# A change to a kernel

A Trainium2 kernel in Tile for eight cores. Each change is traced through the code before it is run; then its result is given, and at the end why.

## The inputs

From the reference program:

~~~python
kernel_name = 'mk_recurrent_d2_jaxref_r8_0e2e03'
~~~

The reference program's inputs, by name, type and shape, before any split over the cores:

~~~text
L0_attn_x: bfloat16 [32, 256, 128]
L0_attn_Wg_w: bfloat16 [128, 128]
L0_attn_Wg_b: bfloat16 [128]
L0_attn_Wr_w: bfloat16 [128, 128]
L0_attn_Wr_b: bfloat16 [128]
L0_attn_Wk_w: bfloat16 [128, 128]
L0_attn_Wk_b: bfloat16 [128]
L0_attn_Wv_w: bfloat16 [128, 128]
L0_attn_Wv_b: bfloat16 [128]
L0_attn_Wo_w: bfloat16 [128, 128]
L0_attn_Wo_b: bfloat16 [128]
L0_attn_mg: bfloat16 [128]
L0_attn_mr: bfloat16 [128]
L0_attn_mk: bfloat16 [128]
L0_attn_mv: bfloat16 [128]
L0_attn_w: bfloat16 [16, 8]
L0_attn_u: bfloat16 [16, 8]
L0_ffn_W1: bfloat16 [8, 128, 512]
L0_ffn_b1: bfloat16 [8, 512]
L0_ffn_W2: bfloat16 [8, 512, 128]
L0_ffn_b2: bfloat16 [8, 128]
L1_attn_Wqkv: bfloat16 [384, 128]
L1_attn_Wproj: bfloat16 [128, 128]
L1_attn_bproj: bfloat16 [128]
L1_ffn_gate_w: bfloat16 [8, 128]
L1_ffn_gate_b: bfloat16 [8]
L1_ffn_w1: bfloat16 [8, 128, 128]
L1_ffn_b1: bfloat16 [8, 128]
L1_ffn_w2: bfloat16 [8, 128, 128]
L1_ffn_b2: bfloat16 [8, 128]
L1_ffn_w3: bfloat16 [8, 128, 128]
L1_ffn_b3: bfloat16 [8, 128]
~~~

## The kernel

This version passes the check below. Lines that stand in the diff are not repeated here, as marked.

~~~python
import ml_dtypes
import numpy as np
from contextlib import ExitStack
import concourse.bass as bass
from concourse import mybir
A = mybir.AluOpType
F = mybir.ActivationFunctionType
X = mybir.AxisListType.X
BF = mybir.dt.bfloat16
F16 = mybir.dt.float16
F32 = mybir.dt.float32
# ... lines 12 to 19 stand in the diff
    ident = np.eye(128, dtype=np.float32)
    blk = np.kron(np.eye(16), np.ones((8, 8))).astype(np.float32) / 8.0
    z = np.zeros((128, 112), np.float32)
    z[np.arange(128), 48 + np.arange(128) // 8] = 1.0 / 8.0
# ... lines 24 to 30 stand in the diff
def kernel(tc, ins, outs):
    nc = tc.nc
    v, s, g, t, sy = nc.vector, nc.scalar, nc.gpsimd, nc.tensor, nc.sync
    c32 = nc.inline_tensor(_consts32(), name="consts_f32")
    c16 = nc.inline_tensor(_consts16(), name="consts_bf16")
    with ExitStack() as ctx:
        sb = ctx.enter_context(tc.sbuf_pool(name="sb", bufs=1))
        ck = ctx.enter_context(tc.sbuf_pool(name="ck", bufs=2))
        wk = ctx.enter_context(tc.sbuf_pool(name="wk", bufs=2))
        hp = ctx.enter_context(tc.sbuf_pool(name="hp", bufs=6))
        dr = ctx.enter_context(tc.tile_pool(name="dr", bufs=2, space=bass.MemoryType.DRAM))
        psh = ctx.enter_context(tc.psum_pool(name="psh", bufs=3))
        psy = ctx.enter_context(tc.psum_pool(name="psy", bufs=2))
        psm = ctx.enter_context(tc.psum_pool(name="psm", bufs=3))
        def pm(name="m"):
            return psm.tile([128, 512], F32, name=name, tag="m")
        def ph(name="h"):
# ... lines 48 to 117 stand in the diff
            v.tensor_scalar(out=ve[:], in0=var, scalar1=float(eps), scalar2=None, op0=A.add)
            sh = wk.tile([P, n], I32, name="sh", tag=tag + "sh")
            v.tensor_scalar(out=sh[:], in0=ve[:].bitcast(I32), scalar1=1, scalar2=None, op0=A.logical_shift_right)
            y = wk.tile([P, n], F32, name="y", tag=tag + "y")
            v.tensor_scalar(out=y[:].bitcast(I32), in0=sh[:], scalar1=-1.0, scalar2=float(0x5F3759DF), op0=A.mult, op1=A.add)
            a = wk.tile([P, n], F32, name="a", tag=tag + "a")
            for i in range(iters):
                v.tensor_tensor(out=a[:], in0=y[:], in1=y[:], op=A.mult)
# ... lines 126 to 146 stand in the diff
                t.transpose(p[:, i * 128:(i + 1) * 128], xn[:, i, :], identf)
            for b in range(2):
                o = xT[:, b, 1:257].rearrange("f (p i) -> f i p", i=4)
                i_ = p[:].rearrange("f (i b p) -> f b i p", i=4, b=2)[:, b]
                if b == 0:
                    s.activation(out=o, in_=i_, func=F.Copy)
                else:
# ... lines 154 to 191 stand in the diff
        for c in range(4):
# ... lines 193 to 209 stand in the diff
        decc = sb.tile([128, 2], F32, name="decc")
        s.activation(out=decc[:, 0:1], in_=rT[:, 10:11], func=F.Exp)
        s.activation(out=decc[:, 1:2], in_=decc[:, 0:1], func=F.Exp, scale=-1.0)
        v.tensor_scalar(out=dec[:], in0=dec[:], scalar1=decc[:, 1:2], scalar2=None, op0=A.mult)
        bsc = sb.tile([128, 3], F32, name="bsc")
        v.tensor_scalar(out=bsc[:, 0:1], in0=rT[:, 7:8], scalar1=0.5, scalar2=None, op0=A.mult)
        v.tensor_scalar(out=bsc[:, 1:2], in0=rT[:, 8:9], scalar1=0.25, scalar2=None, op0=A.mult)
        v.tensor_scalar(out=bsc[:, 2:3], in0=rT[:, 9:10], scalar1=0.5, scalar2=None, op0=A.mult)
        p = psm.tile([128, 1024], BF, name="tr2", tag="m")
        for n in range(6):
            t.transpose(p[:, n * 128:(n + 1) * 128], wnat[:, n, :], ident)
        wmix = sb.tile([128, 4, 2, 128], FR, name="wmix")
        for n in range(4):
            v.tensor_scalar(out=wmix[:, n, 0, :], in0=p[:, n * 128:(n + 1) * 128], scalar1=rT[:, n:n + 1], scalar2=None, op0=A.mult)
            s.activation(out=wmix[:, n, 1, :], in_=p[:, n * 128:(n + 1) * 128], func=F.Copy, scale=omm[:, n:n + 1])
        woT = sb.tile([128, 128], FR, name="woT")
# ... lines 226 to 238 stand in the diff
            vp = proj(1, c)
            kv = wk.tile([128, 512], F32, name="kv", tag="f", bufs=12)
            v.scalar_tensor_tensor(out=kv[:], in0=vp[:], scalar=rT[:, 5:6], in1=kf[:], op0=A.add, op1=A.mult)
            acc = wk.tile([128, 512], F32, name="acc", tag="f", bufs=12)
            v.tensor_tensor_scan(out=acc[:], data0=dec[:], data1=kv[:], initial=0.0, op0=A.mult, op1=A.add)
            v.scalar_tensor_tensor(out=acc[:], in0=kv[:], scalar=rT[:, 11:12], in1=acc[:], op0=A.mult, op1=A.add)
            rp = proj(2, c)
            rw = wk.tile([128, 512], FR, name="rw", tag="f", bufs=12)
            v.scalar_tensor_tensor(out=rw[:], in0=rp[:], scalar=rT[:, 6:7], in1=acc[:], op0=A.add, op1=A.mult)
            gp = proj(3, c)
            tg = wk.tile([128, 512], F32, name="tg", tag="f", bufs=12)
            s.activation(out=tg[:], in_=gp[:], func=F.Tanh, bias=bsc[:, 0:1], scale=0.5)
            cp = pm("cp")
            t.matmul(cp[:], lhsT=center, rhs=rw[:], start=True, stop=True)
            sq = wk.tile([128, 512], FR, name="sq", tag="f", bufs=12)
            s.activation(out=sq[:], in_=cp[:], func=F.Square)
            cent = wk.tile([128, 512], F32, name="cent", tag="f", bufs=12)
            v.scalar_tensor_tensor(out=cent[:], in0=tg[:], scalar=1.0, in1=cp[:], op0=A.add, op1=A.mult)
            vp = pm("varp")
            for q in range(4):
                t.matmul(vp[0:64, 0:128], lhsT=zsel[:, 48 - 16 * q:112 - 16 * q], rhs=sq[:, q * 128:(q + 1) * 128], start=q == 0, stop=q == 3)
            rstd = wk.tile([64, 128], FR, name="rstd")
            rsqrt(rstd[:], vp[0:64, 0:128], 128, 1e-5, 2, "gn")
            rp = pm("rsp")
            for q in range(4):
# ... lines 264 to 277 stand in the diff
            u = wk.tile([128, 512], F32, name="u", tag="f", bufs=12)
            v.scalar_tensor_tensor(out=u[:], in0=th[:], scalar=1.0, in1=yp[:], op0=A.add, op1=A.mult)
            G = wk.tile([128, 512], F32, name="G", tag="f", bufs=12)
            v.scalar_tensor_tensor(out=G[:], in0=sp[:], scalar=bias, in1=u[:], op0=A.add, op1=A.mult)
            p = pm("Gp")
            for i in range(4):
# ... lines 284 to 329 stand in the diff
            mx = wk.tile([128, 4], F32, name="mx", tag=tag + "mx")
            v.tensor_reduce(out=mx[:], in_=src[:], axis=X, op=A.max)
            eq = wk.tile([128, 4, 8], F32, name="eq", tag=tag + "eq")
            v.tensor_tensor(out=eq[:], in0=src[:], in1=bc(mx[:]), op=A.is_equal)
            v.tensor_tensor(out=eq[:], in0=eq[:], in1=riota[:], op=A.mult)
            ix = wk.tile([128, 4], F32, name="ix", tag=tag + "ix")
            v.tensor_reduce(out=ix[:], in_=eq[:], axis=X, op=A.max)
# ... lines 337 to 444 stand in the diff
                dst = outs[0][:, :, :].rearrange("(r b) n d -> r (b n) d", r=8)[:, 512 * c:512 * c + 512, :].rearrange("r (p i) d -> p r i d", i=4)
                for r in range(8):
                    dq[r % 2].dma_start(out=dst[:, r], in_=every[:, c, r, :].rearrange("p (i d) -> p i d", i=4))
~~~

## The check

Each version is built for the chip and then run in the instruction-level simulator with its race detector on. The run must end, and the outputs must be finite and agree with the reference within bounds. A version can fail by a data race, a semaphore race, a deadlock, NaN or inf, wrong values, a read of memory that it has not written, or a refusal by the build. The simulator fills memory that was never written with NaN and refuses most reads of bytes that still belong to an earlier tile. Tile gives a tile its slot at its first write; tiles of one tag take their slots in the order in which the code first writes them, while other ready work may be reordered; a deadlock over slots is found when the kernel is built.

## Change 1, to the kernel above

~~~diff
--- before.py
+++ after.py
@@ -12,8 +12,7 @@
 FR = mybir.dt.float32r
 I32 = mybir.dt.int32
 E = 8
-DVE_BLK = {(e, c) for e in range(E) for c in range(4) if c == 3 or (c == 1 and e % 2 == 0)}
-DVE_MASK = {(e, c) for e in range(E) for c in range(4) if c == 0}
+DVE_RELU = {(e, k) for e in range(E) for k in range(4) if k == 3 or (k == 1 and e % 2 == 0)}
 def input_shard_spec():
     return {"L0_attn_x": (("core_a", "core_b", "hbm"), None, None)}
 def _consts32():
@@ -24,7 +23,9 @@
     sel_t = np.zeros((128, 4, 128), np.float32)
     for q in range(4):
         sel_t[16 * q + np.arange(128) // 8, q, np.arange(128)] = 1.0
-    return np.concatenate([ident, ident - blk, z, sel_t.reshape(128, 512)], axis=1)
+    iota = np.tile(np.arange(8, dtype=np.float32), (128, 8))
+    sel = np.tile((np.eye(8, dtype=np.float32) - 0.5).reshape(1, 64), (128, 1))
+    return np.concatenate([ident, ident - blk, z, sel_t.reshape(128, 512), iota, 8 - iota, sel], axis=1)
 def _consts16():
     ident = np.eye(128, dtype=np.float32)
     return np.concatenate([ident, -ident], axis=1).astype(ml_dtypes.bfloat16)
@@ -48,70 +49,67 @@
             return psh.tile([128, 512], F32, name=name, tag="h")
         def py(name="y"):
             return psy.tile([128, 512], F32, name=name, tag="y")
+        dq = [sy, s]
         xs_ = []
         for c in range(2):
             xc = ck.tile([128, 4, 128], BF, name="x_sb")
-            [sy, s][c].dma_start(out=xc[:], in_=ins["L0_attn_x"][2 * c:2 * c + 2, :, :].rearrange("b n d -> (b n) d").rearrange("(p i) d -> p i d", i=4))
+            dq[c].dma_start(out=xc[:], in_=ins["L0_attn_x"][2 * c:2 * c + 2, :, :].rearrange("b n d -> (b n) d").rearrange("(p i) d -> p i d", i=4))
             xs_.append(xc)
-        k16 = sb.tile([128, 256], BF, name="k16")
-        sy.dma_start(out=k16[:], in_=c16[:, :])
-        ident, nident = k16[:, 0:128], k16[:, 128:256]
-        k32 = sb.tile([128, 880], FR, name="k32")
+        k32 = sb.tile([128, 1072], FR, name="k32")
         s.dma_start(out=k32[:].bitcast(F32), in_=c32[:, :])
         identf = k32[:, 0:128].bitcast(F32)
         center = k32[:, 128:256]
         zsel = k32[:, 256:368]
         selT = k32[0:64, 368:880].rearrange("p (q f) -> p q f", q=4)
+        iota8 = k32[:, 880:944].bitcast(F32).rearrange("p (a e) -> p a e", e=8)
+        riota = k32[:, 944:976].bitcast(F32).rearrange("p (a e) -> p a e", e=8)
+        halfsel = k32[:, 1008:1072].bitcast(F32).rearrange("p (a e) -> p a e", e=8)
+        W1 = sb.tile([128, E, 512], FR, name="W1")
+        for e in range(0, E, 2):
+            g.dma_start(out=W1[:, e:e + 2, :], in_=ins["L0_ffn_W1"][e:e + 2, :, :].rearrange("e d f -> d e f"))
+        k16 = sb.tile([128, 256], BF, name="k16")
+        sy.dma_start(out=k16[:], in_=c16[:, :])
+        ident, nident = k16[:, 0:128], k16[:, 128:256]
         wnat = sb.tile([128, 6, 128], BF, name="wnat")
-        dq = [sy, s]
-        for n, nm in enumerate(["L0_attn_Wk_w", "L0_attn_Wv_w", "L0_attn_Wr_w", "L0_attn_Wg_w", "L0_attn_Wo_w", "L1_attn_Wproj"]):
-            dq[n % 2].dma_start(out=wnat[:, n, :], in_=ins[nm][:, :])
+        wsrc = ["L0_attn_Wk_w", "L0_attn_Wv_w", "L0_attn_Wr_w", "L0_attn_Wg_w", "L0_attn_Wo_w", "L1_attn_Wproj"]
         rows = sb.tile([32, 128], BF, name="rows")
         rowsrc = ["L0_attn_mk", "L0_attn_mv", "L0_attn_mr", "L0_attn_mg", "L0_attn_Wk_b", "L0_attn_Wv_b", "L0_attn_Wr_b", "L0_attn_Wg_b", "L0_attn_Wo_b", "L1_attn_bproj"]
+        for n in range(4):
+            sy.dma_start(out=wnat[:, n, :], in_=ins[wsrc[n]][:, :])
         for n, nm in enumerate(rowsrc):
-            g.dma_start(out=rows[n:n + 1, :], in_=ins[nm][:].unsqueeze(0))
+            sy.dma_start(out=rows[n:n + 1, :], in_=ins[nm][:].unsqueeze(0))
         sy.dma_start(out=rows[10:11, :], in_=ins["L0_attn_w"][:, :].rearrange("h d -> (h d)").unsqueeze(0))
-        s.dma_start(out=rows[11:12, :], in_=ins["L0_attn_u"][:, :].rearrange("h d -> (h d)").unsqueeze(0))
+        sy.dma_start(out=rows[11:12, :], in_=ins["L0_attn_u"][:, :].rearrange("h d -> (h d)").unsqueeze(0))
         sy.dma_start(out=rows[12:20, :], in_=ins["L1_ffn_b1"][:, :])
-        s.dma_start(out=rows[20:28, :], in_=ins["L1_ffn_b2"][:, :])
+        sy.dma_start(out=rows[20:28, :], in_=ins["L1_ffn_b2"][:, :])
         NR = 28
         b1n = sb.tile([8, 512], BF, name="b1n")
         sy.dma_start(out=b1n[:], in_=ins["L0_ffn_b1"][:, :])
-        W1 = sb.tile([128, E, 512], FR, name="W1")
         W2 = sb.tile([128, E, 4, 128], BF, name="W2")
-        for e in range(E):
-            g.dma_start(out=W1[:, e, :], in_=ins["L0_ffn_W1"][e, :, :])
-            if e % 2 == 1:
-                sy.dma_start(out=W2[:, e - 1:e + 1, :, :], in_=ins["L0_ffn_W2"][e - 1:e + 1, :, :].rearrange("e (p c) d -> p e c d", c=4))
+        for e in range(0, E, 2):
+            sy.dma_start(out=W2[:, e:e + 2, :, :], in_=ins["L0_ffn_W2"][e:e + 2, :, :].rearrange("e (p c) d -> p e c d", c=4))
+        for n in range(4, 6):
+            sy.dma_start(out=wnat[:, n, :], in_=ins[wsrc[n]][:, :])
         b2r = sb.tile([8, 128], BF, name="b2r")
-        s.dma_start(out=b2r[:], in_=ins["L0_ffn_b2"][:, :])
+        sy.dma_start(out=b2r[:], in_=ins["L0_ffn_b2"][:, :])
         b3r = sb.tile([8, 128], BF, name="b3r")
-        s.dma_start(out=b3r[:], in_=ins["L1_ffn_b3"][:, :])
+        sy.dma_start(out=b3r[:], in_=ins["L1_ffn_b3"][:, :])
         gwn = sb.tile([8, 128], BF, name="gwn")
-        s.dma_start(out=gwn[:], in_=ins["L1_ffn_gate_w"][:, :])
+        sy.dma_start(out=gwn[:], in_=ins["L1_ffn_gate_w"][:, :])
         gb = sb.tile([1, 8], FR, name="gb")
-        g.dma_start(out=gb[:], in_=ins["L1_ffn_gate_b"][:].unsqueeze(0))
         wqkvn = sb.tile([128, 3, 128], BF, name="wqkvn")
-        s.dma_start(out=wqkvn[:], in_=ins["L1_attn_Wqkv"][:, :].rearrange("(a p) m -> p a m", p=128))
+        sy.dma_start(out=wqkvn[:], in_=ins["L1_attn_Wqkv"][:, :].rearrange("(a p) m -> p a m", p=128))
         w1r = sb.tile([128, E, 128], FR, name="w1r")
-        g.dma_start(out=w1r[:], in_=ins["L1_ffn_w1"][:, :, :].rearrange("e d o -> d e o"))
         ew = sb.tile([128, 2, E, 128], BF, name="ew")
-        for n, nm in enumerate(["L1_ffn_w2", "L1_ffn_w3"]):
-            dq[n % 2].dma_start(out=ew[:, n, :, :], in_=ins[nm][:, :, :].rearrange("e d o -> d e o"))
         ones32 = sb.tile([1, 128], F32, name="ones32")
         v.memset(ones32[:], 1.0)
         ones1 = sb.tile([1, 128], FR, name="ones1")
         v.tensor_copy(out=ones1[:], in_=ones32[:])
-        iota8 = sb.tile([128, 4, 8], F32, name="iota8")
-        riota = sb.tile([128, 4, 8], F32, name="riota")
-        for e in range(8):
-            g.memset(iota8[:, :, e], float(e))
-            g.memset(riota[:, :, e], float(8 - e))
         dec = sb.tile([128, 512], F32, name="dec")
         g.memset(dec[:], 1.0)
         g.memset(dec[:].rearrange("p (b n) -> p b n", b=2)[:, :, 0], 0.0)
-        bsel = sb.tile([128, E, 4, E], BF, name="bsel")
-        g.memset(bsel[:], 0.0)
+        g.dma_start(out=gb[:], in_=ins["L1_ffn_gate_b"][:].unsqueeze(0))
+        g.dma_start(out=w1r[:], in_=ins["L1_ffn_w1"][:, :, :].rearrange("e d o -> d e o"))
         def rsqrt(out, var, n, eps, iters, tag):
             P = var.shape[0]
             ve = wk.tile([P, n], F32, name="ve", tag=tag + "ve")
@@ -126,21 +124,62 @@
                 v.scalar_tensor_tensor(out=a[:], in0=a[:], scalar=-0.5, in1=ve[:], op0=A.mult, op1=A.mult)
                 o = out if i == iters - 1 else y[:]
                 v.scalar_tensor_tensor(out=o, in0=a[:], scalar=1.5, in1=y[:], op0=A.add, op1=A.mult)
-        def layernorm(xin, dst, tag):
-            st = wk.tile([128, 4, 6], F32, name="st", tag=tag + "st")
-            mv = wk.tile([128, 4, 2], F32, name="mv", tag=tag + "mv")
-            for i in range(4):
-                v.bn_stats(st[:, i, :], xin[:, i, :])
-            for i in range(4):
+        def stats(xins, tag):
+            n = 4 * len(xins)
+            st = wk.tile([128, n, 6], F32, name="st", tag=tag + "st")
+            mv = wk.tile([128, n, 2], F32, name="mv", tag=tag + "mv")
+            for i in range(n):
+                v.bn_stats(st[:, i, :], xins[i // 4][:, i % 4, :])
+            for i in range(n):
                 v.bn_aggr(mv[:, i, :], st[:, i, :])
-            rs = wk.tile([128, 4], F32, name="rs", tag=tag + "rs")
-            rsqrt(rs[:], mv[:, :, 1], 4, 1e-5, 3, tag)
-            for i in range(4):
-                (g if i % 2 else v).tensor_scalar(out=dst[:, i, :], in0=xin[:, i, :], scalar1=mv[:, i, 0:1], scalar2=rs[:, i:i + 1], op0=A.subtract, op1=A.mult)
+            rs = wk.tile([128, n], F32, name="rs", tag=tag + "rs")
+            rsqrt(rs[:], mv[:, :, 1], n, 1e-5, 3, tag)
+            return mv, rs
+        def normalise(xin, dst, mv, rs, tag):
+            nm = wk.tile([128, 4], F32, name="nm", tag=tag + "nm")
+            v.scalar_tensor_tensor(out=nm[:], in0=mv[:, :, 0], scalar=-1.0, in1=rs, op0=A.mult, op1=A.mult)
+            for i in range(4):
+                if i % 2:
+                    s.activation(out=dst[:, i, :], in_=xin[:, i, :], func=F.Identity, scale=rs[:, i:i + 1], bias=nm[:, i:i + 1])
+                else:
+                    v.tensor_scalar(out=dst[:, i, :], in0=xin[:, i, :], scalar1=mv[:, i, 0:1], scalar2=rs[:, i:i + 1], op0=A.subtract, op1=A.mult)
+        mv0, rs0 = stats(xs_, "l0")
         xTs, mTs, mBs = [], [], []
+        hv, ha, hr, ht = (wk.tile([128, 8], F32, name=n) for n in ("hv", "ha", "hr", "ht"))
+        for c in range(2):
+            v.tensor_tensor(out=hv[:, 4 * c:4 * c + 4], in0=xs_[c][:, :, 0], in1=xs_[c][:, :, 1], op=A.add)
+        v.scalar_tensor_tensor(out=hv[:], in0=mv0[:, :, 0], scalar=-2.0, in1=hv[:], op0=A.mult, op1=A.add)
+        v.tensor_tensor(out=hv[:], in0=hv[:], in1=rs0[:], op=A.mult)
+        v.scalar_tensor_tensor(out=ha[:], in0=hv[:], scalar=-1.0, in1=hv[:], op0=A.mult, op1=A.max)
+        v.tensor_scalar(out=hr[:], in0=ha[:], scalar1=8388608.0, scalar2=8388608.0, op0=A.add, op1=A.subtract)
+        v.tensor_tensor(out=ht[:], in0=hr[:], in1=ha[:], op=A.is_gt)
+        v.tensor_tensor(out=hr[:], in0=hr[:], in1=ht[:], op=A.subtract)
+        v.tensor_scalar(out=ht[:], in0=hv[:], scalar1=0.0, scalar2=2.0, op0=A.is_ge, op1=A.mult)
+        v.scalar_tensor_tensor(out=hr[:], in0=ht[:], scalar=-1.0, in1=hr[:], op0=A.add, op1=A.mult)
+        v.tensor_scalar(out=ht[:], in0=hr[:], scalar1=3.5, scalar2=0.125, op0=A.subtract, op1=A.mult)
+        v.tensor_scalar(out=ht[:], in0=ht[:], scalar1=12582912.0, scalar2=12582912.0, op0=A.add, op1=A.subtract)
+        v.scalar_tensor_tensor(out=hr[:], in0=ht[:], scalar=-8.0, in1=hr[:], op0=A.mult, op1=A.add)
+        oh = wk.tile([128, 8, 8], F32, name="oh")
+        v.tensor_tensor(out=oh[:], in0=hr[:].unsqueeze(2).broadcast_to([128, 8, 8]), in1=iota8, op=A.is_equal)
+        m0 = wk.tile([128, 8, 8], BF, name="m0")
+        v.tensor_tensor(out=m0[:, :, 1:8], in0=oh[:, :, 1:8], in1=oh[:, :, 0:7], op=A.add)
+        v.tensor_tensor(out=m0[:, :, 0:1], in0=oh[:, :, 0:1], in1=oh[:, :, 7:8], op=A.add)
+        for c in range(2):
+            p = psm.tile([128, 1024], BF, name="mTp", tag="m")
+            for i in range(4):
+                t.transpose(p[0:8, i * 128:(i + 1) * 128], m0[:, 4 * c + i, :], ident)
+            mT = ck.tile([8, 512], F16, name="mT")
+            v.tensor_copy(out=mT[:].rearrange("e (p i) -> e i p", i=4), in_=p[0:8, 0:512].rearrange("e (i p) -> e i p", i=4))
+            md = dr.tile([8, 512], F16, name="md")
+            s.dma_start(out=md[:], in_=mT[:])
+            mB = ck.tile([128, E, 512], F16, name="mB", tag="bB", bufs=3)
+            for q in range(2):
+                s.dma_start(out=mB[:, 4 * q:4 * q + 4, :], in_=md[4 * q:4 * q + 4, :].rearrange("e n -> (e n)").unsqueeze(0).broadcast_to([128, 2048]).rearrange("p (e n) -> p e n", e=4))
+            mTs.append(mT)
+            mBs.append(mB)
         for c in range(2):
             xn = ck.tile([128, 4, 128], F32, name="xn")
-            layernorm(xs_[c], xn, "l0")
+            normalise(xs_[c], xn, mv0[:, 4 * c:4 * c + 4, :], rs0[:, 4 * c:4 * c + 4], "l0")
             xT = ck.tile([128, 2, 258], FR, name="xT")
             p = pm("xTp")
             for i in range(4):
@@ -154,38 +193,6 @@
                     v.tensor_copy(out=o, in_=i_)
             v.tensor_copy(out=xT[:, :, 0:1], in_=xT[:, :, 256:257])
             xTs.append(xT)
-            hv = wk.tile([128, 4], F32, name="hv")
-            ha = wk.tile([128, 4], F32, name="ha")
-            hr = wk.tile([128, 4], F32, name="hr")
-            ht = wk.tile([128, 4], F32, name="ht")
-            g.tensor_tensor(out=hv[:], in0=xn[:, :, 0], in1=xn[:, :, 1], op=A.add)
-            v.scalar_tensor_tensor(out=ha[:], in0=hv[:], scalar=-1.0, in1=hv[:], op0=A.mult, op1=A.max)
-            v.tensor_scalar(out=hr[:], in0=ha[:], scalar1=8388608.0, scalar2=8388608.0, op0=A.add, op1=A.subtract)
-            v.tensor_tensor(out=ht[:], in0=hr[:], in1=ha[:], op=A.is_gt)
-            v.tensor_tensor(out=hr[:], in0=hr[:], in1=ht[:], op=A.subtract)
-            v.tensor_scalar(out=ht[:], in0=hv[:], scalar1=0.0, scalar2=2.0, op0=A.is_ge, op1=A.mult)
-            v.scalar_tensor_tensor(out=hr[:], in0=ht[:], scalar=-1.0, in1=hr[:], op0=A.add, op1=A.mult)
-            v.tensor_scalar(out=hr[:], in0=hr[:], scalar1=16.0, scalar2=None, op0=A.add)
-            for m in (16.0, 16.0, 8.0):
-                v.tensor_scalar(out=ht[:], in0=hr[:], scalar1=m, scalar2=-m, op0=A.is_ge, op1=A.mult)
-                v.tensor_tensor(out=hr[:], in0=hr[:], in1=ht[:], op=A.add)
-            oh = wk.tile([128, 4, 8], F32, name="oh")
-            v.tensor_tensor(out=oh[:], in0=hr[:].unsqueeze(2).broadcast_to([128, 4, 8]), in1=iota8[:], op=A.is_equal)
-            m0 = wk.tile([128, 4, 8], BF, name="m0")
-            v.tensor_tensor(out=m0[:, :, 1:8], in0=oh[:, :, 1:8], in1=oh[:, :, 0:7], op=A.add)
-            v.tensor_tensor(out=m0[:, :, 0:1], in0=oh[:, :, 0:1], in1=oh[:, :, 7:8], op=A.add)
-            p = psm.tile([128, 1024], BF, name="mTp", tag="m")
-            for i in range(4):
-                t.transpose(p[0:8, i * 128:(i + 1) * 128], m0[:, i, :], ident)
-            mT = ck.tile([8, 512], F16, name="mT")
-            v.tensor_copy(out=mT[:].rearrange("e (p i) -> e i p", i=4), in_=p[0:8, 0:512].rearrange("e (i p) -> e i p", i=4))
-            md = dr.tile([8, 512], F16, name="md")
-            sy.dma_start(out=md[:], in_=mT[:])
-            mB = ck.tile([128, E, 512], F16, name="mB", tag="bB", bufs=3)
-            for q in range(2):
-                sy.dma_start(out=mB[:, 4 * q:4 * q + 4, :], in_=md[4 * q:4 * q + 4, :].rearrange("e n -> (e n)").unsqueeze(0).broadcast_to([128, 2048]).rearrange("p (e n) -> p e n", e=4))
-            mTs.append(mT)
-            mBs.append(mB)
         rT = sb.tile([128, 32], F32, name="rT")
         p = psm.tile([128, 1024], BF, name="tr1", tag="m")
         t.transpose(p[:, 0:NR], rows[0:NR, :], ident[0:NR, 0:NR])
@@ -193,17 +200,17 @@
             t.transpose(p[:, 32 + 8 * c:40 + 8 * c], b1n[:].rearrange("e (f c) -> e c f", c=4)[:, c, :], ident[0:8, 0:8])
         v.tensor_copy(out=rT[:, 0:NR], in_=p[:, 0:NR])
         b1T = sb.tile([128, 4, 8], F32, name="b1T")
-        nb1T = sb.tile([128, 4, 8], F32, name="nb1T")
         v.tensor_copy(out=b1T[:], in_=p[:, 32:64].rearrange("p (c e) -> p c e", c=4))
-        v.tensor_scalar(out=nb1T[:], in0=b1T[:], scalar1=-1.0, scalar2=None, op0=A.mult)
+        rb1 = sb.tile([128, 4, 8], F16, name="rb1")
+        v.tensor_scalar(out=rb1[:], in0=b1T[:], scalar1=0.0, scalar2=None, op0=A.max)
+        bsel = sb.tile([128, 4, E, E], F16, name="bsel")
+        for c in range(4):
+            v.tensor_tensor(out=bsel[:, c], in0=rb1[:, c, :].unsqueeze(2).broadcast_to([128, E, E]), in1=halfsel, op=A.mult)
         nb2T = sb.tile([128, 8], F32, name="nb2T")
         v.tensor_scalar(out=nb2T[:], in0=rT[:, 20:28], scalar1=-1.0, scalar2=None, op0=A.mult)
         bsel2 = sb.tile([128, E, E], BF, name="bsel2")
         g.memset(bsel2[:], 0.0)
         for e in range(8):
-            for c in range(4):
-                if (e, c) in DVE_BLK:
-                    g.tensor_copy(out=bsel[:, e, c, e:e + 1], in_=b1T[:, c, e:e + 1])
             g.tensor_copy(out=bsel2[:, e, e:e + 1], in_=rT[:, 20 + e:21 + e])
         omm = sb.tile([128, 4], F32, name="omm")
         v.tensor_scalar(out=omm[:], in0=rT[:, 0:4], scalar1=-1.0, scalar2=1.0, op0=A.mult, op1=A.add)
@@ -226,13 +233,12 @@
         s.activation(out=woT[:], in_=p[:, 512:640], func=F.Copy, scale=0.125)
         wpT = sb.tile([128, 128], BF, name="wpT")
         s.activation(out=wpT[:], in_=p[:, 640:768], func=F.Copy, scale=0.5)
-        o1s = []
         def proj(n, c):
             ps = pm("proj")
             t.matmul(ps[:], lhsT=wmix[:, n, 0, :], rhs=xTs[c][:, :, 1:257], start=True, stop=False)
             t.matmul(ps[:], lhsT=wmix[:, n, 1, :], rhs=xTs[c][:, :, 0:256], start=False, stop=True)
             return ps
-        for c in range(2):
+        def attn0(c):
             kp = proj(0, c)
             kf = wk.tile([128, 512], F32, name="kf", tag="f", bufs=12)
             s.activation(out=kf[:], in_=kp[:], func=F.Identity, bias=rT[:, 4:5])
@@ -264,14 +270,15 @@
                 t.matmul(rp[:, q * 128:(q + 1) * 128], lhsT=selT[:, q, :], rhs=rstd[:], start=True, stop=True)
             o1 = ck.tile([128, 512], FR, name="o1")
             v.tensor_tensor(out=o1[:], in0=cent[:], in1=rp[:], op=A.mult)
-            o1s.append(o1)
+            return o1
+        def consts0():
+            p = pm("ce0p")
+            t.matmul(p[0:8, 0:128], lhsT=ident[0:8, 0:8], rhs=b2r[:], start=True, stop=False)
+            for e in range(E):
+                for k in range(4):
+                    t.matmul(p[0:8, 0:128], lhsT=bsel[:, k, e, :], rhs=W2[:, e, k, :], start=False, stop=(e, k) == (E - 1, 3))
+            s.activation(out=ce0[:], in_=p[0:8, 0:128], func=F.Copy)
         ce0 = sb.tile([8, 128], F16, name="ce0")
-        p = pm("ce0p")
-        t.matmul(p[0:8, 0:128], lhsT=ident[0:8, 0:8], rhs=b2r[:], start=True, stop=False)
-        bl = sorted(DVE_BLK)
-        for n, (e, c) in enumerate(bl):
-            t.matmul(p[0:8, 0:128], lhsT=bsel[:, e, c, :], rhs=W2[:, e, c, :], start=False, stop=n == len(bl) - 1)
-        s.activation(out=ce0[:], in_=p[0:8, 0:128], func=F.Copy)
         def gated(yp, sp, bias, tscale, base, dst, strided):
             th = wk.tile([128, 512], F32, name="th", tag="f", bufs=12)
             s.activation(out=th[:], in_=yp[:], func=F.Tanh, scale=tscale)
@@ -284,46 +291,46 @@
                 src = G[:].rearrange("f (p i) -> f i p", i=4)[:, i, :] if strided else G[:, i * 128:(i + 1) * 128]
                 t.transpose(p[:, i * 128:(i + 1) * 128], src, identf)
             v.tensor_tensor(out=dst[:].rearrange("p i d -> p (i d)"), in0=p[:], in1=base[:].rearrange("p i d -> p (i d)"), op=A.add)
-        x1s = []
-        for c in range(2):
+        def moe0(c, o1):
             yp = py("y0")
-            first = True
             for e in range(E):
+                xm = hp.tile([128, 512], FR, name="xm", bufs=4)
+                (v if c == 0 and e in (0, 2) else g).tensor_tensor(out=xm[:].rearrange("p (b n) -> p b n", b=2), in0=xTs[c][:, :, 1:257].bitcast(F32), in1=mBs[c][:, e, :].rearrange("p (b n) -> p b n", b=2), op=A.mult)
                 for k in range(4):
                     hps = ph("h0")
-                    t.matmul(hps[:], lhsT=W1[:, e, :].rearrange("d (f k) -> d k f", k=4)[:, k, :], rhs=xTs[c][:, :, 1:257], start=True, stop=True)
+                    t.matmul(hps[:], lhsT=W1[:, e, :].rearrange("d (f k) -> d k f", k=4)[:, k, :], rhs=xm[:], start=True, stop=True)
                     hh = hp.tile([128, 512], F16, name="hh")
-                    if (e, k) in DVE_BLK:
-                        v.scalar_tensor_tensor(out=hh[:], in0=hps[:], scalar=nb1T[:, k, e:e + 1], in1=mBs[c][:, e, :], op0=A.max, op1=A.mult)
+                    if (e, k) in DVE_RELU:
+                        v.tensor_scalar(out=hh[:], in0=hps[:], scalar1=b1T[:, k, e:e + 1], scalar2=0.0, op0=A.add, op1=A.max)
                     else:
-                        hr_ = hp.tile([128, 512], F16, name="hr_")
-                        s.activation(out=hr_[:], in_=hps[:], func=F.Relu, bias=b1T[:, k, e:e + 1])
-                        (v if (e, k) in DVE_MASK else g).tensor_tensor(out=hh[:], in0=hr_[:], in1=mBs[c][:, e, :], op=A.mult)
-                    t.matmul(yp[:], lhsT=W2[:, e, k, :], rhs=hh[:], start=first, stop=False)
-                    first = False
+                        s.activation(out=hh[:], in_=hps[:], func=F.Relu, bias=b1T[:, k, e:e + 1])
+                    t.matmul(yp[:], lhsT=W2[:, e, k, :], rhs=hh[:], start=(e, k) == (0, 0), stop=False)
             t.matmul(yp[:], lhsT=ce0[:], rhs=mTs[c][:], start=False, stop=True)
             sp = pm("s0")
-            t.matmul(sp[:], lhsT=woT[:], rhs=o1s[c][:], start=True, stop=True)
+            t.matmul(sp[:], lhsT=woT[:], rhs=o1[:], start=True, stop=True)
             x1 = ck.tile([128, 4, 128], F32, name="x1")
             gated(yp, sp, bsc[:, 1:2], 0.25, xs_[c], x1, True)
-            x1s.append(x1)
-        p = psm.tile([128, 1024], BF, name="tr3", tag="m")
-        for a in range(3):
-            t.transpose(p[:, a * 128:(a + 1) * 128], wqkvn[:, a, :], ident)
-        t.transpose(p[:, 384:392], gwn[:], ident[0:8, 0:8])
+            return x1
         wq = sb.tile([128, 384], FR, name="wq")
-        pq = p[:, 0:384].rearrange("p (h c) -> p h c", c=24)
-        s.activation(out=wq[:, 0:128].rearrange("p (h d) -> p h d", h=16), in_=pq[:, :, 0:8], func=F.Copy)
-        s.activation(out=wq[:, 128:256].rearrange("p (h d) -> p h d", h=16), in_=pq[:, :, 8:16], func=F.Copy)
-        s.activation(out=wq[:, 256:384].rearrange("p (d h) -> p h d", h=16), in_=pq[:, :, 16:24], func=F.Copy)
         gwT = sb.tile([128, 8], FR, name="gwT")
-        s.activation(out=gwT[:], in_=p[:, 384:392], func=F.Copy)
         ce1 = sb.tile([8, 128], F16, name="ce1")
-        p = pm("ce1p")
-        t.matmul(p[0:8, 0:128], lhsT=ident[0:8, 0:8], rhs=b3r[:], start=True, stop=False)
-        for e in range(E):
-            t.matmul(p[0:8, 0:128], lhsT=bsel2[:, e, :], rhs=ew[:, 1, e, :], start=False, stop=e == E - 1)
-        s.activation(out=ce1[:], in_=p[0:8, 0:128], func=F.Copy)
+        for n, nm in enumerate(["L1_ffn_w2", "L1_ffn_w3"]):
+            sy.dma_start(out=ew[:, n, :, :], in_=ins[nm][:, :, :].rearrange("e d o -> d e o"))
+        def weights1():
+            p = psm.tile([128, 1024], BF, name="tr3", tag="m")
+            for a in range(3):
+                t.transpose(p[:, a * 128:(a + 1) * 128], wqkvn[:, a, :], ident)
+            t.transpose(p[:, 384:392], gwn[:], ident[0:8, 0:8])
+            pq = p[:, 0:384].rearrange("p (h c) -> p h c", c=24)
+            s.activation(out=wq[:, 0:128].rearrange("p (h d) -> p h d", h=16), in_=pq[:, :, 0:8], func=F.Copy)
+            s.activation(out=wq[:, 128:256].rearrange("p (h d) -> p h d", h=16), in_=pq[:, :, 8:16], func=F.Copy)
+            s.activation(out=wq[:, 256:384].rearrange("p (d h) -> p h d", h=16), in_=pq[:, :, 16:24], func=F.Copy)
+            s.activation(out=gwT[:], in_=p[:, 384:392], func=F.Copy)
+            p = pm("ce1p")
+            t.matmul(p[0:8, 0:128], lhsT=ident[0:8, 0:8], rhs=b3r[:], start=True, stop=False)
+            for e in range(E):
+                t.matmul(p[0:8, 0:128], lhsT=bsel2[:, e, :], rhs=ew[:, 1, e, :], start=False, stop=e == E - 1)
+            s.activation(out=ce1[:], in_=p[0:8, 0:128], func=F.Copy)
         def bc(ap):
             return ap.unsqueeze(2).broadcast_to([128, 4, 8])
         def top(src, tag):
@@ -337,108 +344,126 @@
             oh_ = wk.tile([128, 4, 8], F32, name="oh_", tag=tag + "oh")
             v.tensor_tensor(out=oh_[:], in0=riota[:], in1=bc(ix[:]), op=A.is_equal)
             return mx, oh_
+        def norm_gate(c, x1):
+            x1n = ck.tile([128, 4, 128], F32, name="x1n")
+            mv, rs = stats([x1], "l1")
+            normalise(x1, x1n, mv, rs[:], "l1")
+            p = pm("hTp")
+            for i in range(4):
+                t.transpose(p[:, i * 128:(i + 1) * 128], x1n[:, i, :], identf)
+            hT = ck.tile([128, 512], FR, name="hT")
+            s.activation(out=hT[:], in_=p[:], func=F.Copy)
+            gp = pm("gatep")
+            for i in range(4):
+                o = gp[:, i * 8:(i + 1) * 8]
+                t.matmul(o, lhsT=hT[:, i * 128:(i + 1) * 128], rhs=gwT[:], start=True, stop=False)
+                t.matmul(o, lhsT=ones1[:], rhs=gb[:], start=False, stop=True)
+            lg = wk.tile([128, 4, 8], F32, name="lg")
+            v.tensor_copy(out=lg[:], in_=gp[:, 0:32].rearrange("p (a b) -> p a b", b=8))
+            mx1, oh1 = top(lg, "t1")
+            lg2 = wk.tile([128, 4, 8], F32, name="lg2")
+            v.scalar_tensor_tensor(out=lg2[:], in0=oh1[:], scalar=-1e30, in1=lg[:], op0=A.mult, op1=A.add)
+            _, oh2 = top(lg2, "t2")
+            ex = wk.tile([128, 4, 8], F32, name="ex")
+            v.tensor_tensor(out=ex[:], in0=lg[:], in1=bc(mx1[:]), op=A.subtract)
+            s.activation(out=ex[:], in_=ex[:], func=F.Exp)
+            sm = wk.tile([128, 4], F32, name="sm_")
+            v.tensor_reduce(out=sm[:], in_=ex[:], axis=X, op=A.add)
+            v.reciprocal(sm[:], sm[:])
+            v.tensor_tensor(out=ex[:, :, 0:2], in0=ex[:, :, 0:2], in1=sm[:].unsqueeze(2).broadcast_to([128, 4, 2]), op=A.mult)
+            cw = wk.tile([128, 4, 8], F32, name="cw")
+            v.tensor_tensor(out=cw[:], in0=oh1[:], in1=ex[:, :, 0:1].broadcast_to([128, 4, 8]), op=A.mult)
+            v.tensor_tensor(out=oh2[:], in0=oh2[:], in1=ex[:, :, 1:2].broadcast_to([128, 4, 8]), op=A.mult)
+            cwb = wk.tile([128, 4, 8], BF, name="cwb")
+            v.tensor_tensor(out=cwb[:], in0=cw[:], in1=oh2[:], op=A.add)
+            p = psm.tile([128, 1024], BF, name="cwTp", tag="m")
+            for i in range(4):
+                t.transpose(p[0:8, i * 128:(i + 1) * 128], cwb[:, i, :], ident)
+            cwT = ck.tile([8, 512], F16, name="cwT")
+            v.tensor_copy(out=cwT[:], in_=p[0:8, 0:512])
+            cd = dr.tile([8, 512], F16, name="cd")
+            sy.dma_start(out=cd[:], in_=cwT[:])
+            cB = ck.tile([128, E, 512], F16, name="cB", tag="bB", bufs=3)
+            for q in range(2):
+                sy.dma_start(out=cB[:, 4 * q:4 * q + 4, :], in_=cd[4 * q:4 * q + 4, :].rearrange("e n -> (e n)").unsqueeze(0).broadcast_to([128, 2048]).rearrange("p (e n) -> p e n", e=4))
+            return hT, cwT, cB
+        def attn1(c, hT):
+            attT = ck.tile([128, 512], F16, name="attT")
+            for j in range(2):
+                q0 = wk.tile([128, 2, 384], F16, name="qkv")
+                for a in range(2):
+                    i = 2 * j + a
+                    pq = pm("qkvp")
+                    t.matmul(pq[:, 0:384], lhsT=hT[:, i * 128:(i + 1) * 128], rhs=wq[:], start=True, stop=True)
+                    s.activation(out=q0[:, a, :], in_=pq[:, 0:384], func=F.Copy)
+                pr = wk.tile([128, 2, 16, 16, 8], BF, name="pr", tag="prod", bufs=3)
+                for a in range(2):
+                    q3 = q0[:, a, 0:128].rearrange("p (h d) -> p h d", h=16).unsqueeze(2).broadcast_to([128, 16, 16, 8])
+                    k3 = q0[:, a, 128:256].rearrange("p (h d) -> p h d", h=16).unsqueeze(1).broadcast_to([128, 16, 16, 8])
+                    (g if (j == 1 and a == 1) else v).tensor_tensor(out=pr[:, a], in0=q3, in1=k3, op=A.mult)
+                sc = pm("sc")
+                prr = pr[:].rearrange("p a h g d -> p (a h g) d")
+                for d in range(8):
+                    t.matmul(sc[:], lhsT=ident, rhs=prr[:, :, d], start=d == 0, stop=d == 7)
+                mx = wk.tile([128, 32], BF, name="amx")
+                v.tensor_reduce(out=mx[:], in_=sc[:].rearrange("p (h g) -> p h g", g=16), axis=X, op=A.max)
+                t.matmul(sc[:].rearrange("p (h g) -> p h g", g=16), lhsT=nident, rhs=mx[:].unsqueeze(2).broadcast_to([128, 32, 16]), start=False, stop=True, skip_group_check=True)
+                ee = wk.tile([128, 2, 16, 16], F16, name="ee")
+                s.activation(out=ee[:], in_=sc[:].rearrange("p (a h g) -> p a h g", a=2, g=16), func=F.Exp, scale=0.125)
+                av = pm("av")
+                eer = ee[:].rearrange("p a h g -> p (a h) g")
+                for gg in range(16):
+                    t.matmul(av[:, 256:288], lhsT=ident, rhs=eer[:, :, gg], start=gg == 0, stop=gg == 15)
+                rd = wk.tile([128, 32], F32, name="rd")
+                v.reciprocal(rd[:], av[:, 256:288])
+                pv = wk.tile([128, 2, 16, 8, 16], F16, name="pv", tag="prod", bufs=3)
+                for a in range(2):
+                    a3 = ee[:, a].unsqueeze(2).broadcast_to([128, 16, 8, 16])
+                    v3 = q0[:, a, 256:384].rearrange("p (d g) -> p d g", d=8).unsqueeze(1).broadcast_to([128, 16, 8, 16])
+                    (g if (j == 0 and a == 1) else v).tensor_tensor(out=pv[:, a], in0=a3, in1=v3, op=A.mult)
+                pvr = pv[:].rearrange("p a h d g -> p (a h d) g")
+                for gg in range(16):
+                    t.matmul(av[:, 0:256], lhsT=ident, rhs=pvr[:, :, gg], start=gg == 0, stop=gg == 15)
+                att = wk.tile([128, 2, 128], BF, name="att")
+                v.tensor_tensor(out=att[:].rearrange("p a (h d) -> p (a h) d", d=8), in0=av[:, 0:256].rearrange("p (h d) -> p h d", d=8), in1=rd[:].unsqueeze(2).broadcast_to([128, 32, 8]), op=A.mult)
+                p = psm.tile([128, 1024], BF, name="attp", tag="m")
+                for a in range(2):
+                    t.transpose(p[:, a * 128:(a + 1) * 128], att[:, a, :], ident)
+                s.activation(out=attT[:, j * 256:(j + 1) * 256], in_=p[:, 0:256], func=F.Copy)
+            return attT
+        def moe1(c, x1, hT, cwT, cB, attT):
+            yp = py("y1")
+            for e in range(E):
+                hps = ph("h1")
+                t.matmul(hps[:], lhsT=w1r[:, e, :], rhs=hT[:], start=True, stop=True)
+                h1 = hp.tile([128, 512], BF, name="h1", tag="hr_")
+                s.activation(out=h1[:], in_=hps[:], func=F.Relu, bias=rT[:, 12 + e:13 + e])
+                hps = ph("h2")
+                t.matmul(hps[:], lhsT=ew[:, 0, e, :], rhs=h1[:], start=True, stop=True)
+                h2 = hp.tile([128, 512], BF, name="h2", tag="hh")
+                v.scalar_tensor_tensor(out=h2[:], in0=hps[:], scalar=nb2T[:, e:e + 1], in1=cB[:, e, :], op0=A.max, op1=A.mult)
+                t.matmul(yp[:], lhsT=ew[:, 1, e, :], rhs=h2[:], start=e == 0, stop=False)
+            t.matmul(yp[:], lhsT=ce1[:], rhs=cwT[:], start=False, stop=True)
+            sp = pm("s1")
+            t.matmul(sp[:], lhsT=wpT[:], rhs=attT[:], start=True, stop=True)
+            fin = ck.tile([128, 4, 128], BF, name="fin")
+            gated(yp, sp, bsc[:, 2:3], 0.5, x1, fin, False)
+            return fin
         every = sb.tile([128, 2, 8, 512], BF, name="every")
+        x1, hg, at = [None] * 2, [None] * 2, [None] * 2
+        o1 = [attn0(0), None]
+        consts0()
+        x1[0] = moe0(0, o1[0])
+        o1[1] = attn0(1)
+        weights1()
+        hg[0] = norm_gate(0, x1[0])
+        at[0] = attn1(0, hg[0][0])
+        x1[1] = moe0(1, o1[1])
+        hg[1] = norm_gate(1, x1[1])
+        at[1] = attn1(1, hg[1][0])
         with tc.collective(replica_groups=[list(range(8))], shared_outs=[every[:]], sems=2) as cc:
             for c in range(2):
-                x1 = x1s[c]
-                x1n = ck.tile([128, 4, 128], F32, name="x1n")
-                layernorm(x1, x1n, "l1")
-                p = pm("hTp")
-                for i in range(4):
-                    t.transpose(p[:, i * 128:(i + 1) * 128], x1n[:, i, :], identf)
-                hT = ck.tile([128, 512], FR, name="hT")
-                s.activation(out=hT[:], in_=p[:], func=F.Copy)
-                gp = pm("gatep")
-                for i in range(4):
-                    o = gp[:, i * 8:(i + 1) * 8]
-                    t.matmul(o, lhsT=hT[:, i * 128:(i + 1) * 128], rhs=gwT[:], start=True, stop=False)
-                    t.matmul(o, lhsT=ones1[:], rhs=gb[:], start=False, stop=True)
-                lg = wk.tile([128, 4, 8], F32, name="lg")
-                v.tensor_copy(out=lg[:], in_=gp[:, 0:32].rearrange("p (a b) -> p a b", b=8))
-                mx1, oh1 = top(lg, "t1")
-                lg2 = wk.tile([128, 4, 8], F32, name="lg2")
-                v.scalar_tensor_tensor(out=lg2[:], in0=oh1[:], scalar=-1e30, in1=lg[:], op0=A.mult, op1=A.add)
-                _, oh2 = top(lg2, "t2")
-                ex = wk.tile([128, 4, 8], F32, name="ex")
-                v.tensor_tensor(out=ex[:], in0=lg[:], in1=bc(mx1[:]), op=A.subtract)
-                s.activation(out=ex[:], in_=ex[:], func=F.Exp)
-                sm = wk.tile([128, 4], F32, name="sm_")
-                v.tensor_reduce(out=sm[:], in_=ex[:], axis=X, op=A.add)
-                v.reciprocal(sm[:], sm[:])
-                v.tensor_tensor(out=ex[:, :, 0:2], in0=ex[:, :, 0:2], in1=sm[:].unsqueeze(2).broadcast_to([128, 4, 2]), op=A.mult)
-                cw = wk.tile([128, 4, 8], F32, name="cw")
-                v.tensor_tensor(out=cw[:], in0=oh1[:], in1=ex[:, :, 0:1].broadcast_to([128, 4, 8]), op=A.mult)
-                v.tensor_tensor(out=oh2[:], in0=oh2[:], in1=ex[:, :, 1:2].broadcast_to([128, 4, 8]), op=A.mult)
-                cwb = wk.tile([128, 4, 8], BF, name="cwb")
-                v.tensor_tensor(out=cwb[:], in0=cw[:], in1=oh2[:], op=A.add)
-                p = psm.tile([128, 1024], BF, name="cwTp", tag="m")
-                for i in range(4):
-                    t.transpose(p[0:8, i * 128:(i + 1) * 128], cwb[:, i, :], ident)
-                cwT = ck.tile([8, 512], F16, name="cwT")
-                v.tensor_copy(out=cwT[:], in_=p[0:8, 0:512])
-                cd = dr.tile([8, 512], F16, name="cd")
-                sy.dma_start(out=cd[:], in_=cwT[:])
-                cB = ck.tile([128, E, 512], F16, name="cB", tag="bB", bufs=3)
-                for q in range(2):
-                    sy.dma_start(out=cB[:, 4 * q:4 * q + 4, :], in_=cd[4 * q:4 * q + 4, :].rearrange("e n -> (e n)").unsqueeze(0).broadcast_to([128, 2048]).rearrange("p (e n) -> p e n", e=4))
-                attT = ck.tile([128, 512], F16, name="attT")
-                for j in range(2):
-                    q0 = wk.tile([128, 2, 384], F16, name="qkv")
-                    for a in range(2):
-                        i = 2 * j + a
-                        pq = pm("qkvp")
-                        t.matmul(pq[:, 0:384], lhsT=hT[:, i * 128:(i + 1) * 128], rhs=wq[:], start=True, stop=True)
-                        s.activation(out=q0[:, a, :], in_=pq[:, 0:384], func=F.Copy)
-                    pr = wk.tile([128, 2, 16, 16, 8], BF, name="pr", tag="prod", bufs=3)
-                    for a in range(2):
-                        q3 = q0[:, a, 0:128].rearrange("p (h d) -> p h d", h=16).unsqueeze(2).broadcast_to([128, 16, 16, 8])
-                        k3 = q0[:, a, 128:256].rearrange("p (h d) -> p h d", h=16).unsqueeze(1).broadcast_to([128, 16, 16, 8])
-                        (g if (j == 1 and a == 1) else v).tensor_tensor(out=pr[:, a], in0=q3, in1=k3, op=A.mult)
-                    sc = pm("sc")
-                    prr = pr[:].rearrange("p a h g d -> p (a h g) d")
-                    for d in range(8):
-                        t.matmul(sc[:], lhsT=ident, rhs=prr[:, :, d], start=d == 0, stop=d == 7)
-                    mx = wk.tile([128, 32], BF, name="amx")
-                    v.tensor_reduce(out=mx[:], in_=sc[:].rearrange("p (h g) -> p h g", g=16), axis=X, op=A.max)
-                    t.matmul(sc[:].rearrange("p (h g) -> p h g", g=16), lhsT=nident, rhs=mx[:].unsqueeze(2).broadcast_to([128, 32, 16]), start=False, stop=True, skip_group_check=True)
-                    ee = wk.tile([128, 2, 16, 16], F16, name="ee")
-                    s.activation(out=ee[:], in_=sc[:].rearrange("p (a h g) -> p a h g", a=2, g=16), func=F.Exp, scale=0.125)
-                    av = pm("av")
-                    eer = ee[:].rearrange("p a h g -> p (a h) g")
-                    for gg in range(16):
-                        t.matmul(av[:, 256:288], lhsT=ident, rhs=eer[:, :, gg], start=gg == 0, stop=gg == 15)
-                    rd = wk.tile([128, 32], F32, name="rd")
-                    v.reciprocal(rd[:], av[:, 256:288])
-                    pv = wk.tile([128, 2, 16, 8, 16], F16, name="pv", tag="prod", bufs=3)
-                    for a in range(2):
-                        a3 = ee[:, a].unsqueeze(2).broadcast_to([128, 16, 8, 16])
-                        v3 = q0[:, a, 256:384].rearrange("p (d g) -> p d g", d=8).unsqueeze(1).broadcast_to([128, 16, 8, 16])
-                        (g if (j == 0 and a == 1) else v).tensor_tensor(out=pv[:, a], in0=a3, in1=v3, op=A.mult)
-                    pvr = pv[:].rearrange("p a h d g -> p (a h d) g")
-                    for gg in range(16):
-                        t.matmul(av[:, 0:256], lhsT=ident, rhs=pvr[:, :, gg], start=gg == 0, stop=gg == 15)
-                    att = wk.tile([128, 2, 128], BF, name="att")
-                    v.tensor_tensor(out=att[:].rearrange("p a (h d) -> p (a h) d", d=8), in0=av[:, 0:256].rearrange("p (h d) -> p h d", d=8), in1=rd[:].unsqueeze(2).broadcast_to([128, 32, 8]), op=A.mult)
-                    p = psm.tile([128, 1024], BF, name="attp", tag="m")
-                    for a in range(2):
-                        t.transpose(p[:, a * 128:(a + 1) * 128], att[:, a, :], ident)
-                    s.activation(out=attT[:, j * 256:(j + 1) * 256], in_=p[:, 0:256], func=F.Copy)
-                yp = py("y1")
-                for e in range(E):
-                    hps = ph("h1")
-                    t.matmul(hps[:], lhsT=w1r[:, e, :], rhs=hT[:], start=True, stop=True)
-                    h1 = hp.tile([128, 512], BF, name="h1", tag="hr_")
-                    s.activation(out=h1[:], in_=hps[:], func=F.Relu, bias=rT[:, 12 + e:13 + e])
-                    hps = ph("h2")
-                    t.matmul(hps[:], lhsT=ew[:, 0, e, :], rhs=h1[:], start=True, stop=True)
-                    h2 = hp.tile([128, 512], BF, name="h2", tag="hh")
-                    v.scalar_tensor_tensor(out=h2[:], in0=hps[:], scalar=nb2T[:, e:e + 1], in1=cB[:, e, :], op0=A.max, op1=A.mult)
-                    t.matmul(yp[:], lhsT=ew[:, 1, e, :], rhs=h2[:], start=e == 0, stop=False)
-                t.matmul(yp[:], lhsT=ce1[:], rhs=cwT[:], start=False, stop=True)
-                sp = pm("s1")
-                t.matmul(sp[:], lhsT=wpT[:], rhs=attT[:], start=True, stop=True)
-                fin = ck.tile([128, 4, 128], BF, name="fin")
-                gated(yp, sp, bsc[:, 2:3], 0.5, x1, fin, False)
+                fin = moe1(c, x1[c], *hg[c], at[c])
                 cc.remote_dma_broadcast_einops(every[:, c], fin[:].rearrange("p i d -> p (i d)"), remote_sem=cc.sems[c], repeat="R p f -> S p R f")
             for c in range(2):
                 cc.wait_inc(cc.sems[c], 16, acquire=[every[:, c]])
~~~

### Trace

1. The diff, hunk by hunk.
 - `DVE_BLK`/`DVE_MASK` become `DVE_RELU`. The f32 constants gain iota, 8-iota and sel (eye - 0.5), 64 columns each.
 - Loads: `k32` is `[128, 1072]`, with `iota8`, `riota` and `halfsel` as views of it. W1 loads in pairs, most loads move to `sy`, and the memset-built `iota8`, `riota` and `bsel` go.
 - `layernorm` splits into `stats` and `normalise`. Hash routing runs once on 8 columns, from x and the statistics. New tags: `nm`, wider `st`, `oh`, `m0`.
 - `nb1T` goes; `rb1` and an F16 `bsel [128, 4, 8, 8]` come.
 - `attn0`, `consts0`, `moe0`, `weights1`, `norm_gate`, `attn1` and `moe1` become functions, reordered. `moe0` adds `xm` FR `[128, 512]`, `bufs=4`, in `hp`.
 - The collective now holds only `moe1`, the broadcast, the waits and the output stores.

2. Constant columns. 128+128+112+512 = 880, plus 3×64 = 1072, which matches the tile. `iota8` is 880:944, 8-iota is 944:1008 and `riota` takes its first 32 columns as `[4, 8]`. `halfsel` is 1008:1072. One DMA writes all of them before any view is read. `riota[:]` in `top` re-slices a three-dimensional view. Closed.

3. Does the new modulo agree? The lines are `(hr-3.5)*0.125`, rounding by adding and subtracting 12582912, then `hr - 8*ht`. For 0: -0.4375 rounds to 0, result 0. For 7: 0.4375 gives 0, result 7. For 8: 0.5625 gives 1, result 0. For -1: -0.5625 gives -1, result 7. For -8: -1.4375 gives -1, result 0. No integer lands on a tie. The input `hv = (x0+x1-2*mean)*rs` equals the old sum `xn0+xn1` up to fp32 rounding, so only a token within about 1e-6 of an integer could flip. Closed.

4. Is masking before the first matmul still correct? With m_e = 0, `xm` is 0 and the expert emits W2·relu(b1), an unwanted term. `bsel[:, k, e, :]` is relu(b1_e)·(δ-0.5). `m0` sets exactly two experts, so the sum over e' of m_e'(δ_ee' - 0.5) is m_e - 1. That is -1 for an unselected expert, which cancels the term, and 0 for a selected one. `consts0` covers all 32 (e, k) pairs, and b2 enters through `ident[0:8, 0:8]`. The group has one `start=True` and one stop at (7, 3). Closed.

5. `normalise`: `nm` = -mean·rs, and Identity computes scale·x + bias = (x-mean)·rs. `rs` is passed as a slice in the l0 calls and as `rs[:]` in the l1 call, so both index correctly. Closed.

6. Slots. `bB` has 3 slots: mB0, mB1, cB0, then cB1. cB1 is first written after `moe0(0)` has read mB0, and `moe1(0)`, the reader of cB0, comes later. Three tiles suffice. The other `ck` tags hold two tiles each over the whole kernel. `hv`, `ha`, `hr` and `ht` each have their own name and are allocated once. The `xm` tiles of one call rotate through 4 slots, each freed by the four matmuls on it. No cycle appears.

7. PSUM: 3 + 2 + 3 = 8 banks as before. `attn0` holds `cp` with `varp` or `rsp`, at most three live. GpSimd's new `xm` product reads `xTs` and `mBs`, both SBUF, so the engine is legal there.

8. Does SBUF still fit? The Trainium skill (SBUF page) gives 224 KiB per partition less 16 KiB of descriptor scratch, about 208 KiB = 212,992 bytes. Bytes per partition, padded to 32:
 - `sb`: k32 4288, W1 16384, k16 512, wnat 1536, rows 256, b1n 1024, W2 8192, b2r+b3r+gwn 768, gb 32, wqkvn 768, w1r 4096, ew 4096, ones 1024, dec 2048: 45,024. rT 128, b1T 128, rb1 64, bsel 512, nb2T 32, bsel2 128, omm+decc+bsc 96: 46,112. wmix 4096, woT 512, wpT 256, ce0 256, wq 1536, gwT 32, ce1 256, every 16384: 69,440.
 - `ck`: x_sb 2048, mT 2048, bB 24576, xn 4096, xT 4160, o1 4096, x1 4096, x1n 4096, hT 4096, cwT 2048, attT 2048, fin 2048: 59,456.
 - `wk`: f 24576, prod 24576, l0 896, l1 640, gn 4096, hv..ht 256, oh 512, m0 256, rstd 1024, both `top` sets 1280, lg/lg2/ex/sm/cw/cwb 1216, qkv 3072, amx 128, ee 2048, rd 256, att 1024: 65,856.
 - `hp`: hh 6×1024 = 6144, hr_ (now h1 alone) 6144, xm 4×2048 = 8192: 20,480.
 Sum: 69,440 + 59,456 + 65,856 + 20,480 = 215,232, which is 2,240 over 212,992.

9. Does the same count admit the passing code? `sb` there: k32 smaller by 768, iota8 and riota 256 more, nb1T 128 more, rb1 absent: 68,992. `ck` 59,456. `wk` smaller by 320 (l0), 64 (l1), 256 (oh) and 128 (m0): 65,088. `hp` 12,288. Sum 205,824, which fits with 7,168 spare. The change adds 9,408, of which `xm` is 8,192. The growth exceeds the spare room.

10. Could a reduction hide the excess? The `hr_` tag stays alive through `h1 = hp.tile(..., tag="hr_")` with the pool's six buffers. All pools are entered on one `ExitStack` and stay open to the end, so none reuses another's space. Dropping the 32-byte padding recovers only a few hundred bytes. The excess stands unless the usable figure is larger than the stated one.

11. The remaining place, the collective. `fin` for c = 0 and 1 is written inside the block, `sems[c]` is separate for each chunk and `wait_inc(..., 16, acquire=...)` is unchanged. The moved computation touches no shared buffer. Closed.

12. Weighing. Arithmetic, routing, slots and ordering all close. The one fault is the SBUF total of 215,232 bytes against 212,992, caused by four 2 KiB `xm` slots on top of 7,168 spare bytes. It would be met at build, before any instruction runs. The uncertainty is the exact usable limit, which is stated only as approximate. The forecast is a refusal for lack of space.

Verdict before the run: the build refuses it (chance of passing: 22 in 100).

### Result

The version was refused by the build.

~~~text
ValueError: Not enough space for pool "hp" with 20 kb per partition, max_allocated=0 in MemoryType.SB. There was 17.65625 kb per partition left
Pool allocated at kernel.py:54
~~~

## Trying a fix

Step 8 found this fault: pool "hp" needs its 20,480 bytes, the message's 20 kb, and 17.65625 kb is left. The shortfall is 2,400 bytes, against the 2,240 counted. With `hr_` gone from `moe0`, its tag's six slots serve `h1` alone and can shrink.

~~~diff
--- before.py
+++ after.py
@@ -437,5 +437,5 @@
                 hps = ph("h1")
                 t.matmul(hps[:], lhsT=w1r[:, e, :], rhs=hT[:], start=True, stop=True)
-                h1 = hp.tile([128, 512], BF, name="h1", tag="hr_")
+                h1 = hp.tile([128, 512], BF, name="h1", tag="hr_", bufs=2)
                 s.activation(out=h1[:], in_=hps[:], func=F.Relu, bias=rT[:, 12 + e:13 + e])
                 hps = ph("h2")
~~~

Two `h1` slots take 2 kb instead of 6, so `hp` needs 6 + 2 + 8 = 16 kb and 1.65625 kb stays free. Each `h1` is read only by the `h2` matmul that follows it, so a third tile waits for an already issued read and no cycle forms. `xm` keeps its four slots. The remaining risk is a later fault, never reached by this build, in the reordered functions or the new masking; the trace closed those. Chance of passing: 83 in 100.

The patched version passed the check.

The pass confirms that the space was the fault and that 16 kb for `hp` fits; the patched version was not run on a chip. The patch cures the shortage and keeps four `xm` slots. It gives up slots: the `h1` tiles had six, now two. `bufs=2` on `xm` would free the same 4 kb; no run tested that.

## Why change 1 failed

All SBUF pools are open together on one `ExitStack`, so their sums must fit the usable space that the Trainium skill's SBUF page puts at about 208 KiB. A pool's sum takes, for each tag, its slots times its largest tile. Before the change `hp` held two tags of six 1 KiB slots, 12 kb, which fitted. The change adds `xm` to it, four slots of 2 KiB, and `h1` keeps all six slots of `hr_`, so `hp` asks for 20 kb where 17.65625 kb is left.

On a chip. The build refuses this version, so no program exists and nothing reaches a chip.

The trace in hindsight. The forecast was right, and steps 8 and 9 decided it. Step 8's 20,480 bytes for `hp` is exact. Its excess of 2,240 is not: the room left was 17.65625 kb, 18,080 bytes, so the shortfall is 2,400 and the space outside `hp` was undercounted by 160 bytes if the limit is 212,992. Step 9's "7,168 spare" carries a similar uncertainty, since no run prints that margin. Step 10's doubt about a larger usable figure is settled: the room was short. Steps 3 to 7 and 11, on modulo, masking, slots and the collective, are borne out only by the patched version, which keeps those lines and passes.

To carry over. When a change adds a multi-slot tile to a nearly full SBUF, sum slots times bytes for every tag of every open pool, and look for an old tag that a leftover use keeps at the pool's full `bufs`.
